# A change to a kernel

A Trainium2 kernel in raw Bass. Each change is traced through the code before it is run; then its result is given, and at the end why.

## The inputs

From the reference program:

~~~python
kernel_name = 'mk_dlrm_tower_d1_rec_r8_ef8a60'
~~~

The reference program's inputs, by name, type and shape:

~~~text
dense_ctx: float32 [2048, 16]
ids: int32 [2048, 32]
tbl_0: float32 [125000, 64]
tbl_1: float32 [12500, 64]
tbl_2: float32 [12500, 64]
tbl_3: float32 [1250, 64]
tbl_4: float32 [1250, 64]
tbl_5: float32 [125000, 64]
tbl_6: float32 [12500, 64]
tbl_7: float32 [12500, 64]
tbl_8: float32 [1000, 64]
tbl_9: float32 [125000, 64]
tbl_10: float32 [12500, 64]
tbl_11: float32 [12500, 64]
tbl_12: float32 [1000, 64]
tbl_13: float32 [1000, 64]
tbl_14: float32 [1250, 64]
tbl_15: float32 [12500, 64]
tbl_16: float32 [1000, 64]
tbl_17: float32 [12500, 64]
tbl_18: float32 [1250, 64]
tbl_19: float32 [1000, 64]
tbl_20: float32 [1000, 64]
tbl_21: float32 [1250, 64]
tbl_22: float32 [1000, 64]
tbl_23: float32 [1250, 64]
tbl_24: float32 [1000, 64]
tbl_25: float32 [1250, 64]
tbl_26: float32 [1000, 64]
tbl_27: float32 [1000, 64]
tbl_28: float32 [1000, 64]
tbl_29: float32 [1250, 64]
tbl_30: float32 [1250, 64]
tbl_31: float32 [1000, 64]
W_top1: float32 [512, 512]
b_top1: float32 [512]
W_top2: float32 [512, 256]
b_top2: float32 [256]
W_top3: float32 [256, 1]
L0_rec_kernel: float32 [64, 496, 64]
~~~

## The kernel

This version passes the check below. Lines that stand in the diff are not repeated here, as marked.

~~~python
from contextlib import ExitStack
import concourse.bass as bass
from concourse import mybir
F32 = mybir.dt.float32
F32R = mybir.dt.float32r
I32 = mybir.dt.int32
ALU = mybir.AluOpType
ACT = mybir.ActivationFunctionType
B, F, E = 2048, 32, 64
DENSE, H1, H2 = 16, 512, 256
P = 128
# ... lines 12 to 78 stand in the diff
        for r in range(P):
            column_tile, s, half = r // 32, r % 32 // 2, r % 2
            quad = kb * Z_QUADS + s
            if quad < QUADS:
                group = DUO[2 * quad + column_tile // 2][column_tile % 2]
                rows.append(field_pairs(group)[half])
            else:
                rows.append(dense)
                dense += 1
    return rows
def dlrm_tower(nc, ids, tables, pair_kernel, dense, w1, b1, w2, b2, w3, z_dram, out):
    with ExitStack() as ctx:
        def psum(name, shape):
            return ctx.enter_context(nc.psum_tensor(name, shape, F32))
        def sem(name):
            return ctx.enter_context(nc.semaphore(name))
        place = [-(-nc.sbuf_base // 32) * 32]
        def sb(name, shape, dt, at=place):
            width = 4
            for s in shape[1:]:
                width *= s
            t = nc.alloc_sbuf_tensor_at(name, shape, dt, offset=at[0])
# ... lines 101 to 114 stand in the diff
        idx = sb("idx", [P, TILES, F], I32)
        identity = sb("identity", [P, P], F32)
        selector = sb("selector", [P, 62], F32)
        w1_sb = sb("w1_sb", [P, 4, H1], F32, freed)
        w2_sb = sb("w2_sb", [P, 4, H2], F32, freed)
        w3_sb = sb("w3_sb", [P, 2], F32, freed)
        b1_sb = sb("b1_sb", [P, 4], F32, freed)
        b2_sb = sb("b2_sb", [P, 2], F32, freed)
        z_sb = sb("z_sb", [P, CHUNKS, Z_BANKS, N], F32, freed)
# ... lines 124 to 149 stand in the diff
        bank_copied = sem("bank_copied")
        bank_spilled = sem("bank_spilled")
        dense_placed = sem("dense_placed")
        weights_landed = sem("weights_landed")
        z_landed = [sem(f"z_landed{c}") for c in range(CHUNKS)]
        h1_ready = sem("h1_ready")
        h1_kept = sem("h1_kept")
        h2_ready = sem("h2_ready")
        h2_kept = sem("h2_kept")
        y_ready = sem("y_ready")
        y_kept = sem("y_kept")
        out_written = sem("out_written")
        SPILLED = (Z_BANKS - 1 + 4) * 16
        def loaded(p, lo, hi):
            stage = stage_of(p)[0]
            if stage < STAGES:
                return staged[stage][lo:hi, :]
# ... lines 167 to 175 stand in the diff
            nc.gpsimd.memset(identity[:], 0.0).then_inc(identity_cleared, 1)
            pool.wait_ge(identity_cleared, 1)
            nc.gpsimd.affine_select(out=identity[:], in_=identity[:], compare_op=ALU.not_equal, fill=1.0, base=0,
# ... lines 179 to 199 stand in the diff
        @block.sync
        def _(sp):
            for p in range(PIECES):
                stage, uses = stage_of(p)
                if uses > 1:
                    sp.wait_ge(kernel_split, p + 1 - (STAGES if p < EARLY else LATE_STAGES))
                for half in range(2):
                    sp.dma_start(loaded(p, half * E, half * E + E), pair_kernel[p]).then_inc(kernel_landed[stage], 16)
            for q in range(4):
                sp.dma_start(z_dram[Z_BANKS - 1, q * 32 + SUM_ROWS:q * 32 + 32, :],
                             dense[q * 4:q * 4 + 4, :]).then_inc(dense_placed, 16)
            def spill(c, kb):
                sp.wait_ge(bank_copied, c * Z_BANKS + kb + 1)
                if kb < Z_BANKS - 1:
                    sp.dma_start(z_dram[kb, :, bass.ds(c * N, N)], sums[:]).then_inc(bank_spilled, 16)
                else:
                    for q in range(4):
                        sp.dma_start(z_dram[kb, q * 32:q * 32 + SUM_ROWS, bass.ds(c * N, N)],
                                     sums[q * 32:q * 32 + SUM_ROWS, :]).then_inc(bank_spilled, 16)
            for kb in range(Z_BANKS - 1):
                spill(0, kb)
            with sp.Fori(1, CHUNKS) as c:
                spill(c - 1, Z_BANKS - 1)
                for kb in range(Z_BANKS - 1):
                    spill(c, kb)
            sp.wait_ge(duo_ready, (CHUNKS - 1) * DUOS + freed_duo)
            for dst, src in ((w1_sb, w1), (w2_sb, w2), (w3_sb, w3), (b1_sb, b1), (b2_sb, b2)):
                sp.dma_start(dst[:], src).then_inc(weights_landed, 16)
            sp.wait_ge(dense_placed, 4 * 16)
            for c in range(CHUNKS):
                if c == CHUNKS - 1:
                    spill(c, Z_BANKS - 1)
                sp.wait_ge(bank_spilled, (c + 1) * SPILLED)
                sp.dma_start(z_sb[:, c], z_dram[:, :, c * N:c * N + N].rearrange("k p n -> p k n")).then_inc(z_landed[c], 16)
            sp.wait_ge(y_kept, CHUNKS)
            sp.dma_start(out, y_sb[:]).then_inc(out_written, 16)
# ... lines 236 to 271 stand in the diff
                kb, s = quad // Z_QUADS, quad % Z_QUADS
                if s == 0 and not (first and kb < 2):
                    pe.wait_ge(bank_copied, c * Z_BANKS + kb - 1)
                for q in range(4):
                    last = nc.tensor.matmul(sum_ps[kb % 2][32 * q:32 * q + 32, :], selector[:, 30 - 2 * s:62 - 2 * s],
                                            products[:, (2 * quad + q // 2) % 4, q % 2, :],
                                            start=(s == 0), stop=(s == Z_QUADS - 1 or quad == QUADS - 1))
                last.then_inc(quad_summed, 1)
            def chunk(c, first):
                if first:
# ... lines 282 to 311 stand in the diff
            add_up(CHUNKS - 1, QUADS - 1, False)
            def layer1(c):
                pe.wait_ge(z_landed[c], 16)
                for n in range(4):
                    if c:
                        pe.wait_ge(h1_kept, (c - 1) * 4 + n + 1)
                    else:
                        pe.wait_ge(duo_multiplied, CHUNKS * DUOS)
                    for kb in range(4):
                        last = nc.tensor.matmul(y_ps[n // 2][:, n % 2, :], w1_sb[:, kb, n * P:n * P + P],
                                                z_sb[:, c, kb, :], start=(kb == 0), stop=(kb == 3))
                    last.then_inc(h1_ready, 1)
            def layer2(c):
                pe.wait_ge(h1_kept, 4 * c + 4)
                for n in range(2):
                    if c:
                        pe.wait_ge(h2_kept, (c - 1) * 2 + n + 1)
                    else:
                        pe.wait_ge(bank_copied, CHUNKS * Z_BANKS)
                    for kb in range(4):
                        last = nc.tensor.matmul(sum_ps[n][:], w2_sb[:, kb, n * P:n * P + P], h1_sb[:, c % 2, kb, :],
                                                start=(kb == 0), stop=(kb == 3))
                    last.then_inc(h2_ready, 1)
            def layer3(c):
                pe.wait_ge(h2_kept, 2 * c + 2)
                if c >= 2:
                    pe.wait_ge(y_kept, c - 1)
                for kb in range(2):
                    last = nc.tensor.matmul(turned[c % 2][0:1, :], w3_sb[:, kb:kb + 1], h2_sb[:, c % 2, kb, :],
                                            start=(kb == 0), stop=(kb == 1))
                last.then_inc(y_ready, 1)
            pe.wait_ge(weights_landed, 5 * 16)
            for step in range(CHUNKS + 2):
                if step < CHUNKS:
                    layer1(step)
                if 1 <= step <= CHUNKS:
                    layer2(step - 1)
                if step >= 2:
# ... lines 350 to 420 stand in the diff
                chunk(c, False)
            copy_bank(CHUNKS - 1, Z_BANKS - 1, False)
            def keep1(c):
                if c >= 2:
                    act.wait_ge(h2_ready, 2 * (c - 1))
                for n in range(4):
                    act.wait_ge(h1_ready, 4 * c + n + 1)
                    nc.scalar.activation(h1_sb[:, c % 2, n, :], y_ps[n // 2][:, n % 2, :], ACT.Relu,
                                         bias=b1_sb[:, n:n + 1]).then_inc(h1_kept, 1)
            def keep2(c):
                if c >= 2:
                    act.wait_ge(y_ready, c - 1)
                for n in range(2):
                    act.wait_ge(h2_ready, 2 * c + n + 1)
                    nc.scalar.activation(h2_sb[:, c % 2, n, :], sum_ps[n][:], ACT.Relu,
                                         bias=b2_sb[:, n:n + 1]).then_inc(h2_kept, 1)
            act.wait_ge(weights_landed, 5 * 16)
            for step in range(CHUNKS + 1):
                if step < CHUNKS:
                    keep1(step)
                if step >= 1:
# ... lines 442 to 460 stand in the diff
                dve.wait_ge(duo_ready, c * DUOS + d + 1)
                s0, s1 = (slot_of(g) for g in DUO[d])
                if s0 == s1:
                    for bank in range(2):
                        last = nc.vector.tensor_tensor(products[:, d % 4, bank, :], y_ps[d % 2][:, bank, :],
                                                       multiplier[:, s0, :], ALU.mult)
                else:
                    last = nc.vector.tensor_tensor(products[:, d % 4], y_ps[d % 2][:],
                                                   multiplier[:, s0:s1 + 1:s1 - s0, :], ALU.mult)
# ... lines 470 to 481 stand in the diff
                    elif d in NEXT_SPLIT:
                        with dve.If(c < CHUNKS - 1):
                            split(c + 1, NEXT_SPLIT[d])
# ... lines 485 to 493 stand in the diff
                chunk(c, False)
            for c in range(CHUNKS):
                dve.wait_ge(y_ready, c + 1)
                nc.vector.tensor_copy(y_sb[:, c * N:c * N + N], turned[c % 2][0:1, :]).then_inc(y_kept, 1)
def kernel(**inputs):
    import numpy as np
    import concourse.bacc as bacc
    from concourse.bass_utils import run_bass_kernel_spmd
    pair_number = {}
    for i in range(F):
# ... lines 504 to 514 stand in the diff
    b1 = np.ascontiguousarray(np.asarray(inputs["b_top1"]).reshape(4, P).T)
    b2 = np.ascontiguousarray(np.asarray(inputs["b_top2"]).reshape(2, P).T)
    dense = np.ascontiguousarray(np.asarray(inputs["dense_ctx"]).T)
    arrays = {"ids": ids, "pair_kernel": pair_kernel, "dense": dense, "w1": w1, "b1": b1, "w2": w2, "b2": b2, "w3": w3}
    for f in range(F):
        arrays[f"tbl_{f}"] = np.ascontiguousarray(inputs[f"tbl_{f}"])
    nc = bacc.Bacc("TRN2", target_bir_lowering=False, num_devices=1)
    ap = {n: nc.dram_tensor(n + "_dram", a.shape, mybir.dt.from_np(a.dtype), kind="ExternalInput").ap()
          for n, a in arrays.items()}
    z_dram = nc.dram_tensor("z_dram", (Z_BANKS, P, B), F32, kind="Internal").ap()
    out = nc.dram_tensor("out_dram", (1, B), F32, kind="ExternalOutput").ap()
    dlrm_tower(nc, ap["ids"], [ap[f"tbl_{f}"] for f in range(F)], ap["pair_kernel"], ap["dense"], ap["w1"], ap["b1"],
               ap["w2"], ap["b2"], ap["w3"], z_dram, out)
    r = run_bass_kernel_spmd(nc, [{n + "_dram": a for n, a in arrays.items()}], core_ids=[0])
    return r.results[0]["out_dram"].reshape(B, 1)
~~~

## The check

Each version is built for the chip and then run in the instruction-level simulator with its race detector on. The run must end, and the outputs must be finite and agree with the reference within bounds. A version can fail by a data race, a semaphore race, a deadlock, NaN or inf, wrong values, a read of memory that it has not written, or a refusal by the build. The simulator fills memory that was never written with NaN and refuses most reads of bytes that still belong to an earlier tile. The race detector takes semaphore waits and drains, with what follows from them, as order. Queue order serves between TensorE's matmuls and transposes, except in the row-tile case below; on another engine it does not order a compute instruction's write after an earlier compute instruction's read, whatever the distance. It also counts as data races, when nothing orders them, two engines on one PSUM bank and 32-partition quadrant, reads included; two matmuls from different row tiles of one tiling mode into one bank and quadrant; and two Pool instructions in which different Q7 cores both read or both write the same 16 partitions, the cores being counted from each operand's start partition. A wait on an engine's compute instruction covers its earlier compute instructions. Most reads of SBUF or PSUM bytes last written under another tensor's name are refused, padding included.

## Change 1, to the kernel above

~~~diff
--- before.py
+++ after.py
@@ -12,67 +12,98 @@
 N = 512
 CHUNKS = B // N
 TILES = N // P
-LEFT = F // 4
-X_SLOTS = F // 2 - 1
-L_SLOT = X_SLOTS
+PAIRS = F // 2
+X_SLOTS = PAIRS - 1
+AC_SLOT, AD_SLOT = X_SLOTS, X_SLOTS + 1
+FOURS = F // 4
+SLOTS = X_SLOTS + 2
 def group_list():
-    groups = []
-    for j in range(2, F):
-        if j % 4 == 3:
-            groups.append(("left", j, j // 4))
-        groups += [("pair", j, k) for k in range(j // 2)]
-    return groups
+    special = {m: [(4 * m + 1, AC_SLOT, m), (4 * m + 2, AD_SLOT, m)] for m in range(FOURS)}
+    groups = [(3, 0, None)] + special[0] + [(2, 2, None), (3, 2, None), (4, 0, None), (5, 0, None)]
+    for j in range(6, F):
+        if j % 4 == 2:
+            groups += [(j, k, None) for k in range(2)] + special[j // 4]
+            groups += [(j, k, None) for k in range(2, j // 2 - 1)]
+        else:
+            groups += [(j, k, None) for k in range(j // 2)]
+    kept = [(F - 5, k, None) for k in range(PAIRS - 3 - KEPT, PAIRS - 3)]
+    groups = [g for g in groups if g not in kept]
+    at = groups.index((F - 2, 0, None))
+    groups.remove(special[FOURS - 1][0])
+    groups[at:at] = [special[FOURS - 1][0]] + kept
+    soon = [(F - 1, k, None) for k in range(3)]
+    groups = [g for g in groups if g not in soon]
+    at = groups.index((F - 2, EARLY_LAST, None))
+    return groups[:at] + soon + groups[at:]
+KEPT = 8
+EARLY_LAST = 7
 def slot_of(group):
-    kind, _, k = group
-    return k if kind == "pair" else L_SLOT
+    return group[1]
 def field_pairs(group):
-    kind, j, k = group
-    if kind == "pair":
-        return (2 * k, j), (2 * k + 1, j)
-    return (4 * k, 4 * k + 1), (4 * k + 2, 4 * k + 3)
-def moving_fields(group):
-    kind, j, k = group
-    return (j,) if kind == "pair" else (4 * k + 1, 4 * k + 3)
+    j, s, m = group
+    if m is None:
+        return (2 * s, j), (2 * s + 1, j)
+    return (4 * m, j), (4 * m + (2 if s == AC_SLOT else 3), j)
 GROUPS = group_list()
 DUOS = len(GROUPS) // 2
 QUADS = len(GROUPS) // 4
 DUO = [sorted(GROUPS[2 * d:2 * d + 2], key=slot_of) for d in range(DUOS)]
-REGULAR = [g for g in GROUPS if g[0] == "pair"]
 Z_QUADS = P // 8
 Z_BANKS = -(-QUADS // Z_QUADS)
 SUM_ROWS = 2 * (QUADS - (Z_BANKS - 1) * Z_QUADS)
-LEFT_COLS = LEFT * 3 * E
 PIECE = 1024
-PIECES = len(GROUPS) * 2 * E // PIECE
+PIECE_GROUPS = PIECE // (2 * E)
+PIECES = len(GROUPS) // PIECE_GROUPS
 STAGES, LATE_STAGES = 4, 2
 EARLY = PIECES - STAGES
 BORROWED_SLOT = X_SLOTS - LATE_STAGES * PIECE // N
-FIRST_BORROWED_FIELD = 2 * BORROWED_SLOT
-ROWS_RING = 8
+ROW_RING = 4
 HALF_RING = 4
+def half_slots():
+    slots = {}
+    for j in range(1, F):
+        if j % 4 >= 2 and j < F - 2:
+            slots[j] = j % 4 - 2
+        elif j < 20:
+            slots[j] = 3 - j % 4
+        else:
+            slots[j] = 2 + j % 2
+    return slots
+HALF_SLOT = half_slots()
+def predecessor(j):
+    here = [i for i in range(1, j) if HALF_SLOT[i] == HALF_SLOT[j]]
+    if here:
+        return here[-1], 0
+    return [i for i in range(1, F) if HALF_SLOT[i] == HALF_SLOT[j]][-1], 1
 def stage_of(p):
     if p < EARLY:
         return p % STAGES, p // STAGES + 1
     return STAGES + (p - EARLY) % LATE_STAGES, (p - EARLY) // LATE_STAGES + 1
-def kernel_piece(group):
-    return 0 if group[0] == "left" else 1 + REGULAR.index(group) * 2 * E // PIECE
 def duos_where(test):
     return [d for d in range(DUOS) if any(test(g) for g in DUO[d])]
-FIRST_DUO = {j: duos_where(lambda g: j in (g[1],))[0] for j in range(2, F)}
-LAST_MOVING = {j: duos_where(lambda g: j in moving_fields(g))[-1] for j in range(1, F)}
-LAST_READ = {s: duos_where(lambda g: g[0] == "pair" and slot_of(g) == s)[-1] for s in range(X_SLOTS)}
-LEFT_DUO = {m: duos_where(lambda g: g[0] == "left" and g[2] == m)[0] for m in range(LEFT)}
-PIECES_BY = {j: min(PIECES, -(-PIECES * (j + 1) // (FIRST_BORROWED_FIELD - 2))) for j in range(F)}
-NEXT_TURN = {FIRST_DUO[F - 2]: 0, FIRST_DUO[F - 1]: 1, FIRST_DUO[F - 1] + 4: 2, FIRST_DUO[F - 1] + 6: 3}
-NEXT_SPLIT = {FIRST_DUO[F - 1] // 2 * 2 + 6: 1}
-def split_before():
+FIRST_DUO = {q: duos_where(lambda g: g[0] // 2 == q and g[2] is None)[0] for q in range(1, PAIRS)}
+FIRST_DUO[0] = 0
+FIRST_OF = {j: duos_where(lambda g: g[0] == j and g[1] >= 3 or g[0] == j < F - 1)[0] for j in range(1, F)}
+LAST_MOVING = {j: duos_where(lambda g: g[0] == j)[-1] for j in range(1, F)}
+LAST_READ = {s: duos_where(lambda g: slot_of(g) == s)[-1] for s in range(X_SLOTS)}
+SPECIAL_DUO = {m: duos_where(lambda g: g[2] == m)[-1] for m in range(FOURS)}
+PIECES_BY = {q: min(PIECES, -(-PIECES * (q + 1) // (BORROWED_SLOT - 1))) for q in range(PAIRS)}
+def split_schedule():
     at = {}
-    for j in range(4, F):
-        early, late = FIRST_DUO[j - 2] + 2, FIRST_DUO[j]
-        at[j] = min(early - 1, late) if j < 10 else early + early % 2 if early + early % 2 <= late else min(early, late)
+    for q in range(2, PAIRS):
+        first = FIRST_DUO[q]
+        places = [predecessor(2 * q + h) for h in range(2)]
+        free = max([LAST_MOVING[i] + 1 for i, last_chunk in places if not last_chunk] or [0])
+        even = free + 2 + free % 2
+        at[2 * q] = even if even < first else first - 1
+        at[2 * q + 1] = min(at[2 * q] + 2, first)
     return at
-SPLIT_BEFORE = split_before()
-COPY_BEFORE = {kb: DUO[2 * (Z_QUADS * (kb + 1) + 1)][-1][1] + 3 for kb in range(Z_BANKS - 1)}
+SPLIT_BEFORE = split_schedule()
+TURN_BEFORE = {q: 0 if q < 4 else max(FIRST_DUO[q - 2], SPLIT_BEFORE[2 * q - 3]) for q in range(2, PAIRS)}
+TURN_BEFORE[3] = 1
+NEXT_SPLIT = {LAST_MOVING[F - 2] + 2: 1, LAST_MOVING[F - 2] + 5: 2, LAST_MOVING[F - 2] + 6: 3}
+NEXT_TURN = {max(FIRST_DUO[PAIRS - 2], SPLIT_BEFORE[F - 3]): 0, SPLIT_BEFORE[F - 1]: 1, LAST_MOVING[F - 2] + 3: 2}
+COPY_BEFORE = {kb: DUO[2 * (Z_QUADS * (kb + 1) + 1)][-1][0] // 2 + 2 for kb in range(Z_BANKS - 1)}
 def z_rows():
     rows, dense = [], 0
     for kb in range(Z_BANKS):
@@ -101,14 +132,12 @@
             at[0] += -(-width // 32) * 32
             return t
         kernel_at = place[0]
-        k_left = sb("k_left", [P, LEFT, 3, E], F32R)
         freed = [place[0]]
-        k_reg = sb("k_reg", [P, len(REGULAR), 2 * E], F32R)
-        staged = [nc.alloc_sbuf_tensor_at(f"staged{i}", [P, PIECE], F32,
-                                          offset=freed[0] + (EARLY - 1 + i) * 4 * PIECE) for i in range(STAGES)]
-        multiplier = sb("multiplier", [P, X_SLOTS + 1, N], F32)
-        rows = sb("rows", [P, ROWS_RING, TILES, E], F32)
-        doubled = sb("doubled", [P, TILES, 2, E], F32)
+        kernel_sb = sb("kernel_sb", [P, len(GROUPS), 2 * E], F32R)
+        staged = [nc.alloc_sbuf_tensor_at(f"staged{i}", [P, PIECE], F32, offset=kernel_at + (EARLY + i) * 4 * PIECE)
+                  for i in range(STAGES)]
+        multiplier = sb("multiplier", [P, SLOTS, N], F32)
+        rows = sb("rows", [P, ROW_RING, TILES, 2, E], F32)
         halves = sb("halves", [P, HALF_RING, 2, N], F32R)
         products = sb("products", [P, 4, 2, N], F32)
         sums = sb("sums", [P, N], F32)
@@ -124,26 +153,25 @@
         h1_sb = sb("h1_sb", [P, 2, 4, N], F32, freed)
         h2_sb = sb("h2_sb", [P, 2, 2, N], F32, freed)
         y_sb = sb("y_sb", [1, B], F32, freed)
-        freed_groups = -(-(freed[0] - kernel_at - 4 * LEFT_COLS) // (4 * 2 * E))
-        freed_duo = FIRST_DUO[REGULAR[freed_groups][1] + 1]
+        freed_duo = -(-(freed[0] - kernel_at) // (4 * 2 * E * 2))
         y_ps = [psum(f"y_ps{i}", [P, 2, N]) for i in range(2)]
         sum_ps = [psum(f"sum_ps{i}", [P, N]) for i in range(2)]
         turned = [psum(f"turned{i}", [P, N]) for i in range(2)]
         ids_landed = sem("ids_landed")
-        rows_landed = [sem(f"rows_landed{i}") for i in range(ROWS_RING)]
-        rows_doubled = sem("rows_doubled")
+        rows_landed = [sem(f"rows_landed{i}") for i in range(ROW_RING)]
         pool_passed = sem("pool_passed")
         identity_cleared = sem("identity_cleared")
         identity_made = sem("identity_made")
         selector_cleared = sem("selector_cleared")
         selector_made = sem("selector_made")
-        zeros_made = sem("zeros_made")
         kernel_landed = [sem(f"kernel_landed{i}") for i in range(STAGES + LATE_STAGES)]
         kernel_high = sem("kernel_high")
         kernel_split = sem("kernel_split")
-        field_turned = sem("field_turned")
-        field_stored = sem("field_stored")
+        pair_turned = sem("pair_turned")
+        pair_stored = sem("pair_stored")
+        special_stored = sem("special_stored")
         field_split = sem("field_split")
+        field_ready = sem("field_ready")
         duo_ready = sem("duo_ready")
         duo_multiplied = sem("duo_multiplied")
         quad_summed = sem("quad_summed")
@@ -167,9 +195,7 @@
             at = BORROWED_SLOT + (stage - STAGES) * PIECE // N
             return multiplier[lo:hi, at:at + PIECE // N, :].rearrange("p s n -> p (s n)")
         def kept(p, lo, hi):
-            if p == 0:
-                return k_left[lo:hi, :, 0:3:2, :]
-            return k_reg[lo:hi, (p - 1) * 8:p * 8, :].rearrange("p g (b e) -> p g b e", e=E)
+            return kernel_sb[lo:hi, p * PIECE_GROUPS:(p + 1) * PIECE_GROUPS, :].rearrange("p g e -> p (g e)")
         block = ctx.enter_context(nc.Block())
         @block.gpsimd
         def _(pool):
@@ -179,21 +205,23 @@
                                     pattern=[[-1, P]], channel_multiplier=1).then_inc(identity_made, 1)
             def gather(c, first):
                 if not first:
-                    for s in range(ROWS_RING):
-                        pool.wait_ge(rows_landed[s], c * (F // ROWS_RING) * TILES * 16)
+                    for s in range(ROW_RING):
+                        pool.wait_ge(rows_landed[s], c * (PAIRS // ROW_RING) * 2 * TILES * 16)
                         pool.sem_inc(pool_passed, 1)
                 src = ids[:, 0] if first else ids[:, bass.ds(c, 1)].rearrange("p o t f -> p (o t) f")
                 pool.dma_start(idx[:], src).then_inc(ids_landed, 16)
                 pool.wait_ge(ids_landed, c * 16 + 16)
                 pool.sem_inc(pool_passed, 1)
-                for j in range(F):
-                    if not first or j >= ROWS_RING:
-                        pool.wait_ge(rows_doubled, c * F + (j - ROWS_RING + 1))
+                for q in range(PAIRS):
+                    if not first or q >= ROW_RING:
+                        pool.wait_ge(pair_turned, c * PAIRS + (q - ROW_RING + 1))
                         pool.sem_inc(pool_passed, 1)
-                    for t in range(TILES):
-                        pool.indirect_dma_start(rows[:, j % ROWS_RING, t, :], None, tables[j],
-                                                bass.IndirectOffsetOnAxis(ap=idx[:, t, j:j + 1], axis=0)
-                                                ).then_inc(rows_landed[j % ROWS_RING], 16)
+                    for h in range(2):
+                        j = 2 * q + h
+                        for t in range(TILES):
+                            pool.indirect_dma_start(rows[:, q % ROW_RING, t, h, :], None, tables[j],
+                                                    bass.IndirectOffsetOnAxis(ap=idx[:, t, j:j + 1], axis=0)
+                                                    ).then_inc(rows_landed[q % ROW_RING], 16)
             gather(0, True)
             with pool.Fori(1, CHUNKS) as c:
                 gather(c, False)
@@ -236,36 +264,24 @@
             sp.wait_ge(out_written, 16)
         @block.tensor
         def _(pe):
-            def turn(c, j, first):
-                pe.wait_ge(rows_doubled, c * F + j + 1)
-                if j == 2:
-                    pe.wait_ge(field_stored, c * F + 1)
-                elif j > 2:
-                    pe.wait_ge(field_split, c * (F - 1) + j - 2)
+            def turn(c, q, first):
+                pe.wait_ge(rows_landed[q % ROW_RING], (c * (PAIRS // ROW_RING) + q // ROW_RING + 1) * 2 * TILES * 16)
+                if q >= 2:
+                    pe.wait_ge(field_split, c * (F - 1) + 2 * q - 3)
                 elif not first:
-                    pe.wait_ge(field_split, c * (F - 1) + j - 1)
+                    pe.wait_ge(field_split, (c - 1) * (F - 1) + F - 3 + 2 * q)
                 for t in range(TILES):
-                    last = nc.tensor.transpose(turned[j % 2][:, t * P:(t + 1) * P],
-                                               doubled[:, t].rearrange("p d e -> p (d e)"),
-                                               identity[:])
-                last.then_inc(field_turned, 1)
+                    last = nc.tensor.transpose(turned[q % 2][:, t * P:(t + 1) * P],
+                                               rows[:, q % ROW_RING, t].rearrange("p h e -> p (h e)"), identity[:])
+                last.then_inc(pair_turned, 1)
             def bilinear(c, d, first):
                 if not first or d >= 2:
                     pe.wait_ge(duo_multiplied, c * DUOS + d - 1)
                 for bank, group in enumerate(DUO[d]):
-                    kind, j, k = group
-                    if kind == "pair":
-                        r = REGULAR.index(group)
-                        parts = [(k_reg[:, r, :], j)]
-                    else:
-                        blocks = k_left[:, k].rearrange("p b e -> p (b e)")
-                        parts = [(blocks[:, 0:2 * E], 4 * k + 1), (blocks[:, E:3 * E], 4 * k + 3)]
-                    for n, (stationary, field) in enumerate(parts):
-                        for half in range(2):
-                            last = nc.tensor.matmul(y_ps[d % 2][:, bank, :], stationary,
-                                                    halves[:, field % HALF_RING, half, :],
-                                                    start=(n == 0 and half == 0),
-                                                    stop=(n == len(parts) - 1 and half == 1))
+                    for half in range(2):
+                        last = nc.tensor.matmul(y_ps[d % 2][:, bank, :], kernel_sb[:, GROUPS.index(group), :],
+                                                halves[:, HALF_SLOT[group[0]], half, :],
+                                                start=(half == 0), stop=(half == 1))
                 last.then_inc(duo_ready, 1)
             def add_up(c, quad, first):
                 pe.wait_ge(duo_multiplied, c * DUOS + 2 * quad + 2)
@@ -282,30 +298,27 @@
                     pe.wait_ge(identity_made, 1)
                     turn(c, 0, first)
                     turn(c, 1, first)
-                    turn(c, 2, first)
-                    turn(c, 3, first)
-                    pe.wait_ge(zeros_made, 1)
-                    pe.wait_ge(selector_made, 2)
-                else:
-                    add_up(c - 1, QUADS - 1, False)
-                pieces = 0
+                pieces, fields = 0, 0
                 for d in range(DUOS):
                     if d in NEXT_TURN and first:
                         turn(c + 1, NEXT_TURN[d], False)
                     elif d in NEXT_TURN:
                         with pe.If(c < CHUNKS - 1):
                             turn(c + 1, NEXT_TURN[d], False)
-                    for j in range(2, F):
-                        if FIRST_DUO[j] == d:
-                            if j + 2 < F:
-                                turn(c, j + 2, first)
-                            pe.wait_ge(field_split, c * (F - 1) + j)
-                    if first and max(map(kernel_piece, DUO[d])) + 1 > pieces:
-                        pieces = max(map(kernel_piece, DUO[d])) + 1
+                    for q in range(2 if first else 3, PAIRS):
+                        if TURN_BEFORE[q] == d:
+                            turn(c, q, first)
+                    if max(g[0] for g in DUO[d]) > fields:
+                        fields = max(g[0] for g in DUO[d])
+                        pe.wait_ge(field_ready, c * (F - 1) + fields)
+                    if first and d * 2 // PIECE_GROUPS + 1 > pieces:
+                        pieces = d * 2 // PIECE_GROUPS + 1
                         pe.wait_ge(kernel_split, pieces)
                     bilinear(c, d, first)
                     if d % 2 and d > 2:
                         add_up(c, d // 2 - 1, first)
+                    elif d == 0 and not first:
+                        add_up(c - 1, QUADS - 1, False)
             chunk(0, True)
             with pe.Fori(1, CHUNKS) as c:
                 chunk(c, False)
@@ -350,71 +363,76 @@
                     layer3(step - 2)
         @block.scalar
         def _(act):
-            def as_groups(ap):
-                return ap.rearrange("p (g b e) -> p g b e", b=2, e=E)
             def kernel_piece_high(p):
                 stage, uses = stage_of(p)
                 act.wait_ge(kernel_landed[stage], uses * 32)
                 if p >= EARLY:
                     act.wait_ge(kernel_split, EARLY)
-                nc.scalar.activation(kept(p, 0, P), as_groups(loaded(p, 0, P)), ACT.Copy).then_inc(kernel_high, 1)
-            def double(c, j):
-                act.wait_ge(rows_landed[j % ROWS_RING], (c * (F // ROWS_RING) + j // ROWS_RING + 1) * TILES * 16)
-                if not isinstance(c, int) or j:
-                    act.wait_ge(field_turned, c * F + j)
-                nc.scalar.activation(doubled[:], rows[:, j % ROWS_RING].unsqueeze(2).broadcast_to([P, TILES, 2, E]),
-                                     ACT.Copy).then_inc(rows_doubled, 1)
-            def store(c, j, first):
-                act.wait_ge(field_turned, c * F + j + 1)
-                bank = turned[j % 2]
-                ops = []
-                if j:
-                    if j > HALF_RING:
-                        act.wait_ge(duo_ready, c * DUOS + LAST_MOVING[j - HALF_RING] + 1)
-                    elif not first:
-                        before = j + F - HALF_RING if j < HALF_RING else F - HALF_RING
-                        act.wait_ge(duo_ready, (c - 1) * DUOS + LAST_MOVING[before] + 1)
-                    last = nc.scalar.activation(halves[:, j % HALF_RING, 0, :], bank[:], ACT.Copy)
-                if j < 2 * X_SLOTS:
+                nc.scalar.activation(kept(p, 0, P), loaded(p, 0, P), ACT.Copy).then_inc(kernel_high, 1)
+            def copy(dst, src):
+                return nc.scalar.activation(dst, src, ACT.Copy)
+            def half(h):
+                return slice(h * E, h * E + E)
+            def store(c, q, first):
+                act.wait_ge(pair_turned, c * PAIRS + q + 1)
+                bank = turned[q % 2]
+                if q == X_SLOTS:
+                    special(c, q // 2, bank, first)
+                for h in range(2):
+                    j = 2 * q + h
+                    if j:
+                        before, last_chunk = predecessor(j)
+                        if not last_chunk:
+                            act.wait_ge(duo_ready, c * DUOS + LAST_MOVING[before] + 1)
+                        elif not first:
+                            act.wait_ge(duo_ready, (c - 1) * DUOS + LAST_MOVING[before] + 1)
+                        last = copy(halves[half(h), HALF_SLOT[j], 0, :], bank[half(h), :])
+                if q < X_SLOTS:
                     if not first:
-                        act.wait_ge(duo_multiplied, (c - 1) * DUOS + LAST_READ[j // 2] + 1)
-                    elif j == FIRST_BORROWED_FIELD:
+                        act.wait_ge(duo_multiplied, (c - 1) * DUOS + LAST_READ[q] + 1)
+                    elif q == BORROWED_SLOT:
                         act.wait_ge(kernel_split, PIECES)
-                    at = j % 2 * E
-                    last = nc.scalar.activation(multiplier[at:at + E, j // 2, :], bank[at:at + E, :], ACT.Copy)
-                if j % 4 == 2:
-                    m = j // 4
-                    if m:
-                        act.wait_ge(duo_multiplied, c * DUOS + LEFT_DUO[m - 1] + 1)
-                    elif not first:
-                        act.wait_ge(duo_multiplied, (c - 1) * DUOS + LEFT_DUO[LEFT - 1] + 1)
-                    act.wait_ge(field_stored, c * F + j - 1)
-                    nc.scalar.activation(multiplier[0:E, L_SLOT, :], multiplier[0:E, j // 2 - 1, :], ACT.Copy)
-                    last = nc.scalar.activation(multiplier[E:P, L_SLOT, :], bank[E:P, :], ACT.Copy)
-                last.then_inc(field_stored, 1)
+                    last = copy(multiplier[:, q, :], bank[:])
+                last.then_inc(pair_stored, 1)
+            def special(c, m, cd, first):
+                if m:
+                    act.wait_ge(duo_multiplied, c * DUOS + SPECIAL_DUO[m - 1] + 1)
+                elif not first:
+                    act.wait_ge(duo_multiplied, (c - 1) * DUOS + SPECIAL_DUO[FOURS - 1] + 1)
+                copy(multiplier[half(0), AC_SLOT:AD_SLOT + 1, :],
+                     multiplier[half(0), 2 * m, :].unsqueeze(1).broadcast_to([E, 2, N]))
+                copy(multiplier[half(1), AC_SLOT, :], cd[half(0), :])
+                copy(multiplier[half(1), AD_SLOT, :], cd[half(1), :]).then_inc(special_stored, 1)
+            def twin(c, q, first):
+                act.wait_ge(pair_stored, c * PAIRS + q + 1)
+                fields = [(h, 2 * q + h) for h in range(2) if 2 * q + h]
+                for h, j in fields:
+                    copy(halves[half(1 - h), HALF_SLOT[j], 0, :], halves[half(h), HALF_SLOT[j], 0, :].bitcast(F32))
+                if q % 2 and q < X_SLOTS:
+                    special(c, q // 2, multiplier[:, q, :], first)
+                for h, j in fields:
+                    act.wait_ge(field_split, c * (F - 1) + j)
+                    copy(halves[half(1 - h), HALF_SLOT[j], 1, :],
+                         halves[half(h), HALF_SLOT[j], 1, :].bitcast(F32)).then_inc(field_ready, 1)
             def copy_bank(c, kb, first):
                 act.wait_ge(quad_summed, c * QUADS + min(Z_QUADS * (kb + 1), QUADS))
                 if not first or kb:
                     act.wait_ge(bank_spilled, c * SPILLED + kb * 16)
                 nc.scalar.activation(sums[:], sum_ps[kb % 2][:], ACT.Copy).then_inc(bank_copied, 1)
             def chunk(c, first):
-                double(c, 0)
-                for j in range(F):
+                for q in range(PAIRS):
                     if first:
-                        for p in range(PIECES_BY[j - 1] if j else 0, PIECES_BY[j]):
+                        for p in range(PIECES_BY[q - 1] if q else 0, PIECES_BY[q]):
                             kernel_piece_high(p)
                     for kb in range(Z_BANKS - 1):
-                        if COPY_BEFORE[kb] == j:
+                        if COPY_BEFORE[kb] == q:
                             copy_bank(c, kb, first)
-                    if not first and j + 1 < F:
-                        double(c, j + 1)
-                    store(c, j, first)
-                    if first and j + 1 < F:
-                        double(c, j + 1)
-                    if j == 8 and not first:
+                    store(c, q, first)
+                    twin(c, q, first)
+                    if q == 2 and not first:
                         copy_bank(c - 1, Z_BANKS - 1, False)
                 for kb in range(Z_BANKS - 1):
-                    if COPY_BEFORE[kb] >= F:
+                    if COPY_BEFORE[kb] >= PAIRS:
                         copy_bank(c, kb, first)
             chunk(0, True)
             with act.Fori(1, CHUNKS) as c:
@@ -442,19 +460,19 @@
                     keep2(step - 1)
         @block.vector
         def _(dve):
-            nc.vector.memset(k_left[:, :, 1, :].bitcast(F32), 0.0).then_inc(zeros_made, 1)
             nc.vector.memset(selector[:], 0.0).then_inc(selector_cleared, 1)
             dve.wait_ge(selector_cleared, 1)
             nc.vector.memset(selector[0:E, 30:31], 1.0).then_inc(selector_made, 1)
             nc.vector.memset(selector[E:P, 31:32], 1.0).then_inc(selector_made, 1)
             def kernel_piece_low(p):
                 dve.wait_ge(kernel_high, p + 1)
-                nc.vector.tensor_tensor(kept(p, E, P), loaded(p, E, P).rearrange("p (g b e) -> p g b e", b=2, e=E),
-                                        kept(p, E, P).bitcast(F32), ALU.subtract).then_inc(kernel_split, 1)
+                nc.vector.tensor_tensor(kept(p, E, P), loaded(p, E, P), kept(p, E, P).bitcast(F32),
+                                        ALU.subtract).then_inc(kernel_split, 1)
             def split(c, j):
-                dve.wait_ge(field_stored, c * F + j + 1)
-                nc.vector.tensor_tensor(halves[:, j % HALF_RING, 1, :], turned[j % 2][:],
-                                        halves[:, j % HALF_RING, 0, :].bitcast(F32), ALU.subtract).then_inc(field_split, 1)
+                dve.wait_ge(pair_stored, c * PAIRS + j // 2 + 1)
+                at = slice(j % 2 * E, j % 2 * E + E)
+                nc.vector.tensor_tensor(halves[at, HALF_SLOT[j], 1, :], turned[j // 2 % 2][at, :],
+                                        halves[at, HALF_SLOT[j], 0, :].bitcast(F32), ALU.subtract).then_inc(field_split, 1)
             def multiply(c, d, first):
                 if not first or d >= 4:
                     dve.wait_ge(quad_summed, c * QUADS + d // 2 - 1)
@@ -470,12 +488,15 @@
                 last.then_inc(duo_multiplied, 1)
             def chunk(c, first):
                 def split_next(j):
-                    if first:
-                        for p in range(PIECES_BY[j - 1] if j > 1 else 0, PIECES_BY[j]):
+                    if first and (j % 2 == 0 or j == 1):
+                        q = j // 2
+                        for p in range(PIECES_BY[q - 1] if q else 0, PIECES_BY[q]):
                             kernel_piece_low(p)
                     split(c, j)
-                for j in range(1 if first else 2, 4):
-                    split_next(j)
+                if first:
+                    for j in range(1, 4):
+                        split_next(j)
+                pairs, fours = 0, 0
                 for d in range(DUOS):
                     if d in NEXT_SPLIT and first:
                         split(c + 1, NEXT_SPLIT[d])
@@ -485,9 +506,13 @@
                     for j in range(4, F):
                         if SPLIT_BEFORE[j] == d:
                             split_next(j)
-                    for j in range(2, F):
-                        if FIRST_DUO[j] == d:
-                            dve.wait_ge(field_stored, c * F + j)
+                    for _, s, m in DUO[d]:
+                        if m is None and s + 1 > pairs:
+                            pairs = s + 1
+                            dve.wait_ge(pair_stored, c * PAIRS + pairs)
+                        elif m is not None and m + 1 > fours:
+                            fours = m + 1
+                            dve.wait_ge(special_stored, c * FOURS + fours)
                     multiply(c, d, first)
             chunk(0, True)
             with dve.Fori(1, CHUNKS) as c:
@@ -504,11 +529,12 @@
         for j in range(i + 1, F):
             pair_number[i, j] = len(pair_number)
     ids = np.ascontiguousarray(np.asarray(inputs["ids"]).reshape(CHUNKS, TILES, P, F).transpose(2, 0, 1, 3))
-    order = [pair_number[p] for g in sorted(GROUPS, key=lambda g: g[0] != "left") for p in field_pairs(g)]
-    k = np.asarray(inputs["L0_rec_kernel"])[:, order, :].reshape(E, PIECES, PIECE)
+    by_pair = np.asarray(inputs["L0_rec_kernel"]).transpose(1, 0, 2)
+    k = np.stack([by_pair[pair_number[i, j]] if i < j else by_pair[pair_number[j, i]].T
+                  for g in GROUPS for i, j in field_pairs(g)], axis=1).reshape(E, PIECES, PIECE)
     pair_kernel = np.ascontiguousarray(k.transpose(1, 0, 2))
     pairs = len(pair_number)
-    w1_rows = [pair_number[r] if isinstance(r, tuple) else pairs + r for r in z_rows()]
+    w1_rows = [pair_number[min(r), max(r)] if isinstance(r, tuple) else pairs + r for r in z_rows()]
     w1 = np.ascontiguousarray(np.asarray(inputs["W_top1"])[w1_rows].reshape(4, P, H1).transpose(1, 0, 2))
     w2 = np.ascontiguousarray(np.asarray(inputs["W_top2"]).reshape(4, P, H2).transpose(1, 0, 2))
     w3 = np.ascontiguousarray(np.asarray(inputs["W_top3"]).reshape(2, P).T)
~~~

### Trace

1. Hunks in order.
   - Constants: groups become (field, slot, m), with 248 groups, AC_SLOT 15, AD_SLOT 16, HALF_SLOT and new schedules.
   - Allocation: one `kernel_sb`, `multiplier` with 17 slots, `rows` [P,4,4,2,E], no `doubled`, `staged` and `freed` moved.
   - Semaphores: `pair_turned`, `pair_stored`, `special_stored` and `field_ready` come in; `rows_doubled`, `zeros_made`, `field_turned` and `field_stored` go.
   - Pool gathers by pair.
   - PE: `turn` transposes a pair, `bilinear` is uniform, and the `selector_made` wait is gone.
   - ACT: `store`, `special`, `twin`.
   - DVE: half-height `split`, new waits.
   - Host: kernel blocks, partly transposed.

2. Are all 496 pairs covered once? The start gives (3,0) = 03,13; (1,AC) = 01,21; (2,AD) = 02,32; (2,2) = 42,52; (3,2) = 43,53; (4,0) and (5,0) give 04,14,05,15. For j=6: k=0,1, then AC = 45,65 and AD = 46,76. At the end, field 29 has k 0..13 plus AC = 28/29 and 30/29; AD = 28/30 and 31/30; field 31 has k 0..14. The moves of `kept` (27,5..12) and `soon` keep the set. 248 groups give DUOS 124, QUADS 62, PIECES 31.

3. Values. For i<j the old layout contracts x_j. For i>j, `by_pair[...].T` contracts the smaller field, and the `multiplier` holds the larger. `w1_rows` uses min,max. Transposed rows are h*64+e, so the AC bottom `cd[half(0)]` is x_{4m+2} and the AD bottom is x_{4m+3}. The twins supply both 64-row halves against the hi/lo kernel. Numerically consistent.

4. Space: 126976 + 34816 + 8192 + 16384 + 16384 + 2048 + 512 + 512 + 256 = 206080 bytes. The old list added 208128, so this shrinks by 2048. Tail tensors need about 78 KB inside `kernel_sb`'s 126976; `freed_duo` rounds up by 1024 bytes per duo in group order, so the PE reads under them have ended. `staged` sits on pieces 27..30, and high pieces from 27 wait `kernel_split` 27. Borrowed slots are 11..14; store 11 waits `kernel_split` 31. AC/AD are outside them.

5. Rows ring: 8 gathers per pair, 128 increments. `turn` waits (4c + q//4 + 1)*128. Pool reuses slot 0 for q=4 after `pair_turned` 1, and for the next chunk's q=0 after 16c-3, which is pair 12 turned. The next use is issued only after that, so counts cannot mix.

6. The removed `selector_made` wait: can `add_up` read `selector` early? It first waits `duo_multiplied` 2 from DVE, whose earlier instructions include both memsets. A wait on an engine's compute instruction covers its earlier compute instructions. `zeros_made` guarded a block that no longer exists.

7. `turned` banks. `turn(q)` waits for fields through 2q-3, both fields of pair q-2. A split follows `pair_stored`, which follows ACT's PSUM reads, so neither PE with readers nor ACT with DVE meet on a bank. Next chunk q=0 waits count 29, q=1 waits 31, and q=2 waits its own field 1. Bank 15's `special` read precedes `pair_stored`. `twin` reads no PSUM.

8. ACT's own hazards. `twin` reads fresh halves after `pair_stored`. Overwriting a half slot: `store` waits `duo_ready` of the predecessor's LAST_MOVING; PE had waited `field_ready`, which ends both twins. So both the twins' reads and PE's reads are finished; DVE's low writes follow `pair_stored`. `special(m)` waits the multiply of SPECIAL_DUO[m-1]. It reads slots 2m and 2m+1, which the next chunk overwrites only after LAST_READ; DVE has waited `special_stored` by then (slot 0: special duo 1, last read duo 113). For m=7, slot 14 was covered by the wait in `twin(14)`.

9. Does the start deadlock? Duo 0 is (3,0),(1,AC) and needs `field_ready` 3. In the first chunk splits 1..3 come first. Store(2) waits `duo_ready` 1 for field 5 (slot 2 after field 1). PE runs duo 0 with turn(2) issued on `field_split` 1. DVE split(4) is before duo 1, 5 and 6 before duo 2, 7 before duo 3. Duo 1 needs `pair_stored` 3, available. Split(6) needs pair_stored 4, thus `duo_ready` 3: PE duo 2 needs only `duo_multiplied` 1 and `field_ready` 4. `twin(3)`'s `special(1)` wants `duo_multiplied` 2, already passed. Turn(5) before PE duo 3 needs split 7, before DVE duo 3, after multiply 2. The chain moves.

10. Middle trips. q=4: LAST_MOVING[5] is 4, split 8 at duo 6, 9 at 7. q=6: LAST_MOVING[9] is 12, splits at 15 and 16. Slot crossing at 20/21: predecessors 17 (last duo 39) and 16, first duo 47. Kernel pieces per pair: PIECES_BY 4,7,10,13,... matches on ACT and DVE. At q=8 ACT waits `kernel_split` 27 on pieces 25,26 of the same block; DVE performs them in `split_next(16)` before waiting for that pair. Closed.

11. Late trips. (29,13),(29,AC) are duo 104, and (30,0) starts duo 109. `special(7)` runs before store 15's halves waits, needing only SPECIAL_DUO[6] = 82, so duo 104 is not circular. Field 30 waits duo 97, field 31 duo 104; splits are at 108 and 109. Turn(c+1,0) at 90 needs split 29, at 88. Turn(c+1,1) at 109 needs split 31; DVE requires only duo 108. Split next 1 at 119 needs LAST_MOVING[30] = 117; turn next 2 at 120; splits 2,3 at 122,123 need store(1), whose limits are duos 108 and 113. Every wait points backwards.

12. Banks and quads. COPY_BEFORE is 10, 13, 16. Quad 32 at d=67 waits bank 0's copy before store 10; quad 48 at d=99 waits the copy before store 13. Quad 61 is now summed after duo 0 of the next chunk. DVE duos 0 and 1 need only 62c-1; duo 2 needs 62c, given then. ACT's delayed copy after `twin(2)` needs quad 61 plus splits 4,5, none of which waits for that copy. PE needs it only at quad 16, d=35.

13. Operands: PSUM is read only by ACT and DVE, halves start at partitions 0 or 64, split operands share quadrants, and float32r outputs are written by ACT or DVE as before. The slice `s0:s1+1:s1-s0` ends at most at 17.

14. No fault survives. The riskiest new access is `twin` writing the other partition half of a reused slot, closed by `store`'s `duo_ready` wait on `predecessor(j)` and PE's `field_ready` wait. The forecast is that the version will pass; residual risk lies in schedule values between the hand-run trips.

Verdict before the run: it passes the check (chance of passing: 85 in 100).

### Result

The version passed the check.

## Why change 1 passed

A near version deadlocked:

~~~text
DeadlockException: Deadlock detected!
simulate(): machine quiescent with 21 timeline(s) still parked — deadlock:
  core 0 I-1066: parked on SemWait { wait: SyncWait { sync_type: semaphore, id: 126, ant_name: Some("bank_copied"), wait_mode: sem_ge_imm, wait_value: Some(2), wait_reg: None }, receive_overhead_ns: 0 }
  core 0 I-1562: parked on SemWait { wait: SyncWait { sync_type: semaphore, id: 124, ant_name: Some("duo_multiplied"), wait_mode: sem_ge_imm, wait_value: Some(41), wait_reg: None }, receive_overhead_ns: 29 }
[cut]
~~~

From that version to this one:

~~~diff
--- before.py
+++ after.py
@@ -22,11 +22,19 @@
     groups = [(3, 0, None)] + special[0] + [(2, 2, None), (3, 2, None), (4, 0, None), (5, 0, None)]
     for j in range(6, F):
-        if j % 4 == 3:
-            groups += special[j // 4]
-        groups += [(j, k, None) for k in range(j // 2 if j % 4 != 2 else j // 2 - 1)]
+        if j % 4 == 2:
+            groups += [(j, k, None) for k in range(2)] + special[j // 4]
+            groups += [(j, k, None) for k in range(2, j // 2 - 1)]
+        else:
+            groups += [(j, k, None) for k in range(j // 2)]
+    kept = [(F - 5, k, None) for k in range(PAIRS - 3 - KEPT, PAIRS - 3)]
+    groups = [g for g in groups if g not in kept]
+    at = groups.index((F - 2, 0, None))
+    groups.remove(special[FOURS - 1][0])
+    groups[at:at] = [special[FOURS - 1][0]] + kept
     soon = [(F - 1, k, None) for k in range(3)]
     groups = [g for g in groups if g not in soon]
     at = groups.index((F - 2, EARLY_LAST, None))
     return groups[:at] + soon + groups[at:]
+KEPT = 8
 EARLY_LAST = 7
 def slot_of(group):
@@ -84,6 +92,8 @@
     at = {}
     for q in range(2, PAIRS):
-        first, before = FIRST_DUO[q], FIRST_DUO[q - 1]
-        even = before + 2 + before % 2
+        first = FIRST_DUO[q]
+        places = [predecessor(2 * q + h) for h in range(2)]
+        free = max([LAST_MOVING[i] + 1 for i, last_chunk in places if not last_chunk] or [0])
+        even = free + 2 + free % 2
         at[2 * q] = even if even < first else first - 1
         at[2 * q + 1] = min(at[2 * q] + 2, first)
@@ -367,4 +377,6 @@
                 act.wait_ge(pair_turned, c * PAIRS + q + 1)
                 bank = turned[q % 2]
+                if q == X_SLOTS:
+                    special(c, q // 2, bank, first)
                 for h in range(2):
                     j = 2 * q + h
@@ -382,11 +394,5 @@
                         act.wait_ge(kernel_split, PIECES)
                     last = copy(multiplier[:, q, :], bank[:])
-                else:
-                    special(c, q // 2, bank, first)
-                    last = act
-                if last is act:
-                    act.sem_inc(pair_stored, 1)
-                else:
-                    last.then_inc(pair_stored, 1)
+                last.then_inc(pair_stored, 1)
             def special(c, m, cd, first):
                 if m:
~~~

The order of the groups could most easily have closed a circle where half slots change hands at fields 20 and 21. Field 20 takes slot 2 from field 17, which also moves in the special group (17, AC_SLOT). Here that group is number 78, so `LAST_MOVING[17]` is 39. `even = free + 2 + free % 2` puts `split(20)` before duo 42. `store(10)` waits `duo_ready` 40, and PE's duo 39 waits only `duo_multiplied` 38, which DVE reaches before duo 42.

In the near version the specials came after field 18, (17, AC_SLOT) being group 84, duo 42. `even = before + 2 + before % 2`, with `before` 38, put `split(20)` before duo 40. DVE then waited `pair_stored` 11, ACT in `store(10)` waited `duo_ready` 43, and PE before duo 42 waited `duo_multiplied` 41, the value in the message. The park on `bank_copied` 2 is likely SP's `spill(0, 1)`, a consequence: bank 0 is copied before `store(10)`, bank 1 only before `store(13)`. The message gives semaphores, not engines, but in the printed code only PE's wait before duo 42 asks for `duo_multiplied` 41; only the assignment of the `bank_copied` park is likely. The deciding rule, that each engine's queue issues in order and a wait blocks what follows, comes from the code and the message's parked waits.

The trace in hindsight. The forecast was right. Step 10 decided it, with "predecessors 17 (last duo 39) and 16, first duo 47"; recounted, both hold. It did not state the split places, 42 and 44, and step 14 named `twin` as the riskiest place instead of this circle. Step 9 is false: "PE duo 2 needs only `duo_multiplied` 1 and `field_ready` 4". `TURN_BEFORE[4]` is 2, so `turn(c, 4, first)` first waits `field_split` 5; `split(5)` precedes `split(6)` on DVE, so no circle follows. The pass settles step 14's doubt about schedule values between the hand-run trips, in the simulator only; the chip was not run.

To carry over. When a reordered schedule makes a field's last use later, as a special group does, recount at each ring handover that the consumer's blocking split comes late enough for the producer's last use to be issued, counting that PE can run at most two duos ahead of DVE.
